# Re-ordering the first layer's steady-state attention loop: later rotary turns, split transposes and value projections, earlier score runs, and shifted input normalisation

A Trainium2 kernel in Tile, reviewed for correctness before it was run.

## The reference

~~~python
import numpy as np
import jax
import jax.numpy as jnp
def _softmax(x, axis=-1):
    return jax.nn.softmax(x, axis=axis)
def _gelu(x):
    return jax.nn.gelu(x, approximate=True)
def _silu(x):
    return jax.nn.silu(x)
def _sigmoid(x):
    return jax.nn.sigmoid(x)
def _layernorm(x, axis=-1, eps=1e-05):
    m = jnp.mean(x, axis=axis, keepdims=True)
    v = jnp.var(x, axis=axis, keepdims=True)
    return (x - m) / jnp.sqrt(v + eps)
def _scatter_add(tgt, idx, src, axis=0):
    return tgt.at[idx].add(src)
def _segment_sum(src, seg, n):
    return jax.ops.segment_sum(src, seg, n)
kernel_name = 'mk_prb_d2_jaxref_r4_e6f30c'
def setup_inputs(seed: int=0):
    np.random.seed(seed)
    _w = jnp.asarray
    def _L0_attn_setup():
        import jax, jax.numpy as jnp
        import numpy as np
        B, S, D = (2, 512, 256)
        H, L = (16, 64)
        ROPE_BASE = 10000.0
        def _rope_tables(seq_len, dim):
            inv_freq = 1.0 / ROPE_BASE ** (2.0 * jnp.arange(0, dim // 2, dtype=jnp.float32) / dim)
            pos = jnp.arange(seq_len, dtype=jnp.float32)
            ang = pos[:, None] * inv_freq[None, :]
            cos = jnp.cos(ang).reshape(1, seq_len, 1, dim // 2)
            sin = jnp.sin(ang).reshape(1, seq_len, 1, dim // 2)
            return (cos, sin)
        def _apply_rope(t, cos, sin):
            tr = t.reshape(*t.shape[:-1], -1, 2)
            x0, x1 = (tr[..., 0], tr[..., 1])
            out = jnp.concatenate([x0 * cos - x1 * sin, x0 * sin + x1 * cos], axis=-1)
            return out.reshape(t.shape)
        key = jax.random.key(seed)
        ks = jax.random.split(key, 5)
        scale = 0.03
        return {'x': jax.random.normal(ks[0], (B, S, D), dtype=jnp.float32), 'Wq': jax.random.normal(ks[1], (D, H * L), dtype=jnp.float32) * scale, 'bq': jnp.zeros((H * L,), dtype=jnp.float32), 'Wk': jax.random.normal(ks[2], (D, H * L), dtype=jnp.float32) * scale, 'bk': jnp.zeros((H * L,), dtype=jnp.float32), 'Wv': jax.random.normal(ks[3], (D, H * L), dtype=jnp.float32) * scale, 'bv': jnp.zeros((H * L,), dtype=jnp.float32), 'Wo': jax.random.normal(ks[4], (H * L, D), dtype=jnp.float32) * scale, 'bo': jnp.zeros((D,), dtype=jnp.float32)}
    _L0_attn_in = _L0_attn_setup()
    def _L0_ffn_setup():
        import jax, jax.numpy as jnp
        import numpy as np
        EPS = 1e-05
        key = jax.random.key(seed)
        kx, kw, kb = jax.random.split(key, 3)
        B, S, K, N = (8, 2048, 256, 256)
        x = jax.random.normal(kx, (B, S, K), dtype=jnp.float32)
        W = jax.random.normal(kw, (N, K), dtype=jnp.float32) * 0.02
        weight_scale = jnp.maximum(jnp.max(jnp.abs(W), axis=1, keepdims=True) / 127.0, EPS)
        weight_int8 = jnp.clip(jnp.round(W / weight_scale), -128, 127).astype(jnp.int8)
        bias = jax.random.normal(kb, (N,), dtype=jnp.float32) * 0.01
        return {'x': x, 'weight_int8': weight_int8, 'weight_scale': weight_scale, 'bias': bias}
    _L0_ffn_in = _L0_ffn_setup()
    def _L1_attn_setup():
        import jax, jax.numpy as jnp
        import numpy as np
        B, N, D, K = (2, 1024, 256, 64)
        key = jax.random.key(seed)
        k1, k2, k3 = jax.random.split(key, 3)
        return {'x': jax.random.normal(k1, (B, N, D), dtype=jnp.float32), 'compare_left': jax.random.normal(k2, (D, K), dtype=jnp.float32) * 0.05, 'compare_right': jax.random.normal(k3, (D, K), dtype=jnp.float32) * 0.05, 'threshold': jnp.zeros((1,), dtype=jnp.float32), 'gate_bias': jnp.zeros((1,), dtype=jnp.float32)}
    _L1_attn_in = _L1_attn_setup()
    def _L1_ffn_setup():
        import jax, jax.numpy as jnp
        import numpy as np
        DIM = 256
        def _reference_tuple_inner(x, W_r, W_k, W_v, mu_r, mu_k):
            B, T, C = x.shape
            x_prev = jnp.concatenate([jnp.zeros((B, 1, C), x.dtype), x[:, :-1, :]], axis=1)
            xr = mu_r * x + (1.0 - mu_r) * x_prev
            xk = mu_k * x + (1.0 - mu_k) * x_prev
            r = jax.nn.sigmoid(jnp.einsum('btc,dc->btd', xr, W_r))
            k = jnp.einsum('btc,dc->btd', xk, W_k)
            k_act = jnp.square(jax.nn.relu(k))
            out = r * jnp.einsum('btc,dc->btd', k_act, W_v)
            new_state = x[:, -1, :]
            return (out, new_state)
        key = jax.random.key(seed)
        ks = jax.random.split(key, 6)
        B, T, C = (8, 512, DIM)
        x = jax.random.normal(ks[0], (B, T, C), dtype=jnp.float32)
        s = 1.0 / np.sqrt(C)
        W_r = jax.random.uniform(ks[1], (C, C), jnp.float32, -s, s)
        W_k = jax.random.uniform(ks[2], (C, C), jnp.float32, -s, s)
        W_v = jax.random.uniform(ks[3], (C, C), jnp.float32, -s, s)
        mu_r = jax.random.uniform(ks[4], (C,), jnp.float32)
        mu_k = jax.random.uniform(ks[5], (C,), jnp.float32)
        return {'x': x, 'W_r': W_r, 'W_k': W_k, 'W_v': W_v, 'mu_r': mu_r, 'mu_k': mu_k}
    _L1_ffn_in = _L1_ffn_setup()
    _d = {'L0_attn_x': _L0_attn_in['x'], 'L0_attn_Wq': _L0_attn_in['Wq'], 'L0_attn_bq': _L0_attn_in['bq'], 'L0_attn_Wk': _L0_attn_in['Wk'], 'L0_attn_bk': _L0_attn_in['bk'], 'L0_attn_Wv': _L0_attn_in['Wv'], 'L0_attn_bv': _L0_attn_in['bv'], 'L0_attn_Wo': _L0_attn_in['Wo'], 'L0_attn_bo': _L0_attn_in['bo'], 'L0_ffn_weight_int8': _L0_ffn_in['weight_int8'], 'L0_ffn_weight_scale': _L0_ffn_in['weight_scale'], 'L0_ffn_bias': _L0_ffn_in['bias'], 'L1_attn_compare_left': _L1_attn_in['compare_left'], 'L1_attn_compare_right': _L1_attn_in['compare_right'], 'L1_attn_threshold': _L1_attn_in['threshold'], 'L1_attn_gate_bias': _L1_attn_in['gate_bias'], 'L1_ffn_W_r': _L1_ffn_in['W_r'], 'L1_ffn_W_k': _L1_ffn_in['W_k'], 'L1_ffn_W_v': _L1_ffn_in['W_v'], 'L1_ffn_mu_r': _L1_ffn_in['mu_r'], 'L1_ffn_mu_k': _L1_ffn_in['mu_k']}
    _x0 = _d['L0_attn_x']
    _d['L0_attn_x'] = jax.random.normal(jax.random.fold_in(jax.random.key(seed), 1), (8, 512, 256), dtype=_x0.dtype)
    del _x0
    return _d
def reference(L0_attn_x, L0_attn_Wq, L0_attn_bq, L0_attn_Wk, L0_attn_bk, L0_attn_Wv, L0_attn_bv, L0_attn_Wo, L0_attn_bo, L0_ffn_weight_int8, L0_ffn_weight_scale, L0_ffn_bias, L1_attn_compare_left, L1_attn_compare_right, L1_attn_threshold, L1_attn_gate_bias, L1_ffn_W_r, L1_ffn_W_k, L1_ffn_W_v, L1_ffn_mu_r, L1_ffn_mu_k):
    def _L0_attn_ref(x, Wq, bq, Wk, bk, Wv, bv, Wo, bo):
        import jax, jax.numpy as jnp
        import numpy as np
        B, S, D = (2, 512, 256)
        H, L = (16, 64)
        ROPE_BASE = 10000.0
        def _rope_tables(seq_len, dim):
            inv_freq = 1.0 / ROPE_BASE ** (2.0 * jnp.arange(0, dim // 2, dtype=jnp.float32) / dim)
            pos = jnp.arange(seq_len, dtype=jnp.float32)
            ang = pos[:, None] * inv_freq[None, :]
            cos = jnp.cos(ang).reshape(1, seq_len, 1, dim // 2)
            sin = jnp.sin(ang).reshape(1, seq_len, 1, dim // 2)
            return (cos, sin)
        def _apply_rope(t, cos, sin):
            tr = t.reshape(*t.shape[:-1], -1, 2)
            x0, x1 = (tr[..., 0], tr[..., 1])
            out = jnp.concatenate([x0 * cos - x1 * sin, x0 * sin + x1 * cos], axis=-1)
            return out.reshape(t.shape)
        b, s, _ = x.shape
        q = (x @ Wq + bq).reshape(b, s, H, L)
        k = (x @ Wk + bk).reshape(b, s, H, L)
        v = (x @ Wv + bv).reshape(b, s, H, L)
        cos, sin = _rope_tables(s, L)
        q = _apply_rope(q, cos, sin)
        k = _apply_rope(k, cos, sin)
        q = jnp.transpose(q, (0, 2, 1, 3))
        k = jnp.transpose(k, (0, 2, 1, 3))
        v = jnp.transpose(v, (0, 2, 1, 3))
        scores = jnp.einsum('bnqd,bnkd->bnqk', q, k) / jnp.sqrt(jnp.float32(L))
        causal = jnp.arange(s)[None, :] <= jnp.arange(s)[:, None]
        scores = jnp.where(causal, scores, -1000000000.0)
        attn = jax.nn.softmax(scores, axis=-1)
        attended = jnp.einsum('bnqk,bnkd->bnqd', attn, v)
        attended = jnp.transpose(attended, (0, 2, 1, 3)).reshape(b, s, H * L)
        return attended @ Wo + bo
    def _L0_ffn_ref(x, weight_int8, weight_scale, bias):
        import jax, jax.numpy as jnp
        import numpy as np
        EPS = 1e-05
        B, S, K = x.shape
        x2 = x.reshape(-1, K)
        x_scale = jnp.maximum(jnp.abs(x2).max() / 127.0, EPS)
        x_int8 = jnp.clip(jnp.round(x2 / x_scale), -128, 127).astype(jnp.int8)
        acc_i32 = jax.lax.dot_general(x_int8, weight_int8.T, dimension_numbers=(((1,), (0,)), ((), ())), preferred_element_type=jnp.int32)
        out = acc_i32.astype(jnp.float32) * x_scale * weight_scale.T
        out = out + bias
        return out.reshape(B, S, -1)
    def _L1_attn_ref(x, compare_left, compare_right, threshold, gate_bias):
        import jax, jax.numpy as jnp
        import numpy as np
        B, N, D, K = (2, 1024, 256, 64)
        dim = x.shape[-1]
        left = x @ compare_left
        right = x @ compare_right
        comparison = jnp.einsum('bik,bjk->bij', left, right) / jnp.sqrt(jnp.float32(dim))
        mask = (comparison > threshold).astype(x.dtype)
        gated = jax.nn.softmax(comparison + gate_bias, axis=-1)
        return mask * gated @ x
    def _L1_ffn_ref(x, W_r, W_k, W_v, mu_r, mu_k):
        import jax, jax.numpy as jnp
        import numpy as np
        DIM = 256
        def _reference_tuple_inner(x, W_r, W_k, W_v, mu_r, mu_k):
            B, T, C = x.shape
            x_prev = jnp.concatenate([jnp.zeros((B, 1, C), x.dtype), x[:, :-1, :]], axis=1)
            xr = mu_r * x + (1.0 - mu_r) * x_prev
            xk = mu_k * x + (1.0 - mu_k) * x_prev
            r = jax.nn.sigmoid(jnp.einsum('btc,dc->btd', xr, W_r))
            k = jnp.einsum('btc,dc->btd', xk, W_k)
            k_act = jnp.square(jax.nn.relu(k))
            out = r * jnp.einsum('btc,dc->btd', k_act, W_v)
            new_state = x[:, -1, :]
            return (out, new_state)
        return _reference_tuple_inner(x, W_r, W_k, W_v, mu_r, mu_k)[0]
    x = L0_attn_x
    xn = _layernorm(x, axis=-1)
    x = x + _L0_attn_ref(xn, L0_attn_Wq, L0_attn_bq, L0_attn_Wk, L0_attn_bk, L0_attn_Wv, L0_attn_bv, L0_attn_Wo, L0_attn_bo) + _L0_ffn_ref(xn, L0_ffn_weight_int8, L0_ffn_weight_scale, L0_ffn_bias)
    xn = _layernorm(x, axis=-1)
    x = x + _L1_attn_ref(xn, L1_attn_compare_left, L1_attn_compare_right, L1_attn_threshold, L1_attn_gate_bias) + _L1_ffn_ref(xn, L1_ffn_W_r, L1_ffn_W_k, L1_ffn_W_v, L1_ffn_mu_r, L1_ffn_mu_k)
    return x
_drawn_inputs = setup_inputs
def setup_inputs(seed=0):
    import zlib
    import numpy as np
    out = dict(_drawn_inputs(seed))
    spreads = {'L0_attn_bq': (0.0, 0.8),
     'L0_attn_bk': (0.0, 0.8),
     'L0_attn_bv': (0.0, 0.1),
     'L0_attn_bo': (0.0, 0.1)}
    factors = {'L0_attn_Wq': 5.069,
     'L0_attn_Wk': 4.985,
     'L0_ffn_bias': 3.717,
     'L1_ffn_W_r': 3.359,
     'L1_ffn_mu_r': 6.863}
    for name, (base, spread) in spreads.items():
        noise = np.random.default_rng([zlib.crc32(name.encode()), seed]).standard_normal(out[name].shape)
        drawn = base * np.exp(spread * noise) if base else spread * noise
        out[name] = jnp.asarray(drawn.astype(out[name].dtype))
    for name, factor in factors.items():
        out[name] = (out[name] * factor).astype(out[name].dtype)
    return out
~~~

## The kernel before

This version passed the check below.

~~~python
from contextlib import ExitStack
import concourse.bass as bass
import concourse.tile as tile
from concourse import mybir
from concourse.masks import make_causal_mask, make_identity
from concourse._compat import with_exitstack
F32 = mybir.dt.float32
BF16 = mybir.dt.bfloat16
I8 = mybir.dt.int8
AF = mybir.ActivationFunctionType
ALU = mybir.AluOpType
AX = mybir.AxisListType
PSUM = bass.MemoryType.PSUM
P = 128
B, S, D = 8, 512, 256
H, L = 16, 64
NT = S // P
NK = D // P
NG = H // 4
NP = H // 2
KC = 64
WARM = 13
LN_EPS = 1e-5
Q_EPS = 1e-5
MASKED = -8e9
BIG = 3.0e38
Q = 32
NH = NP // 4
UNITS = ((15,), (14, 0), (13, 1), (12, 2), (11, 3), (10, 4), (9, 5), (8, 6), (7,))
RUNS = (UNITS[0:2], UNITS[2:4], UNITS[4:6], UNITS[6:8], UNITS[8:9])
PLACE = {i: n for n, i in enumerate(i for us in UNITS for i in us)}
BIAS = 2 * S
TURNS = BIAS + 3 * NP
ROUND = 12582912.0
@with_exitstack
def two_layers(
    ctx: ExitStack, tc, x, turns, Wq, Wk, Wv, Wo, w8, rows, sides, second, gates, out,
):
    nc = tc.nc
    const = ctx.enter_context(tc.tile_pool(name="const", bufs=1))
    big = ctx.enter_context(tc.tile_pool(name="big", bufs=2))
    small = ctx.enter_context(tc.tile_pool(name="small", bufs=8))
    xpool = ctx.enter_context(tc.tile_pool(name="xpool", bufs=1))
    far = ctx.enter_context(tc.tile_pool(name="far", bufs=1, space=bass.MemoryType.DRAM))
    ps = ctx.enter_context(tc.tile_pool(name="ps", bufs=8, space=PSUM))
    def bank(name):
        return ps.tile([P, S], F32, tag="b", name=name)
    def whole(name, columns=S):
        t = big.tile([P, NK * (S + 1)], F32, tag="big", name=name)
        return t[:, : NK * columns].rearrange("p (k n) -> p k n", k=NK)
    def tokens(b):
        return x[b].rearrange("(t p) c -> p t c", p=P)
    def output_tile(name):
        return xpool.tile([P, NT, D], F32, tag="x1", name=name, bufs=3)
    x1_far = [far.tile([P, NT * D], F32, name=f"x1f_{b}") for b in range(B - 1)]
    xn_far = [far.tile([P, NK * S], F32, name=f"xnf_{b}") for b in range(B)]
    def load_x(b, parts=1):
        t = xpool.tile([P, NT, D], F32, tag="x", name=f"x_{b}")
        for h in range(parts):
            rows = slice(h * NT // parts, (h + 1) * NT // parts)
            nc.sync.dma_start(t[:, rows, :], tokens(b)[:, rows, :])
        return t
    cs = const.tile([P, TURNS], F32, name="cs")
    wqkv = [const.tile([P, NG, NK, 4 * L], F32, name=f"w{n}") for n in "qkv"]
    def load_group(which, g, n=1):
        nc.sync.dma_start(wqkv[which][:, g : g + n], (Wq, Wk, Wv)[which][:, g : g + n])
    x_next = [load_x(0, 2)]
    load_group(0, 0)
    load_group(1, 0)
    nc.sync.dma_start(cs, turns)
    load_group(0, 1)
    load_group(1, 1)
    load_group(2, 0, 2)
    load_group(1, 2, 2)
    ident = const.tile([P, P], F32, name="ident")
    make_identity(nc, ident)
    warm = bank("warm")
    for _ in range(WARM):
        nc.tensor.matmul(warm[:, :P], ident, ident, start=True, stop=True)
    cmask = const.tile([P, S], F32, name="cmask")
    nc.gpsimd.memset(cmask, 0.0)
    for j in range(4):
        own = cmask[j * Q : j * Q + Q, S - Q :]
        nc.gpsimd.affine_select(
            out=own, in_=own, compare_op=ALU.is_ge, fill=MASKED, base=0,
            pattern=[[-1, Q]], channel_multiplier=1,
        )
    mhalf = const.tile([P, NT], F32, name="mhalf")
    nc.gpsimd.memset(mhalf, -0.5)
    crl = const.tile([P, NK, 2 * KC], F32, name="crl")
    w2 = wqkv[1].rearrange("p g k n -> p (g k n)")[:, : 3 * NK * D].rearrange(
        "p (j k n) -> p j k n", j=3, k=NK
    )
    gs = const.tile([P, 2 * NK + 2], F32, name="gs")
    nmus = const.tile([P, 2 * NK], F32, name="nmus")
    tg = gs[:, 2 * NK :]
    w8b = const.tile([P, NK, D], BF16, name="w8b")
    rw = const.tile([P, 3, D], F32, name="rw")
    bob = rw[:, 1, :]
    xs = const.tile([P, 2], F32, name="xs")
    def load_second():
        nc.scalar.dma_start(crl, sides.rearrange("(k p) n -> p k n", p=P))
        nc.scalar.dma_start(gs, gates)
    def spread_second():
        nc.vector.tensor_scalar(crl[:, :, :KC], crl[:, :, :KC], 1.0 / D**0.5, None, ALU.mult)
        nc.vector.tensor_scalar(nmus, gs[:, : 2 * NK], -1.0, 1.0, ALU.mult, ALU.add)
    def statistics(src, name, parts=1, power=True):
        st = small.tile([P, NT, 6], F32, tag="st", name=f"st_{name}", bufs=2)
        mv = small.tile([P, NT, 2], F32, tag="mv", name=f"mv_{name}", bufs=2)
        ve = small.tile([P, NT], F32, tag="ve", name=f"ve_{name}", bufs=2)
        rstd = small.tile([P, NT], F32, tag="rstd", name=f"rstd_{name}", bufs=2)
        for h in range(parts):
            rows = slice(h * NT // parts, (h + 1) * NT // parts)
            for t in range(NT)[rows]:
                nc.vector.bn_stats(st[:, t, :], src[:, t, :])
            for t in range(NT)[rows]:
                nc.vector.bn_aggr(mv[:, t, :], st[:, t, :])
            if power:
                nc.vector.tensor_scalar(ve[:, rows], mv[:, rows, 1], LN_EPS, None, ALU.add)
                nc.gpsimd.tensor_tensor(rstd[:, rows], ve[:, rows], mhalf[:, rows], ALU.pow)
        if power:
            return mv, rstd
        def later():
            nc.vector.tensor_scalar(ve, mv[:, :, 1], LN_EPS, None, ALU.add)
            nc.gpsimd.tensor_tensor(rstd, ve, mhalf, ALU.pow)
            return mv, rstd
        return later
    def normalise(src, dst, stats, engine=None):
        mv, rstd = stats
        for t in range(NT):
            (engine or nc.vector).tensor_scalar(
                dst[:, t, :], src[:, t, :], mv[:, t, 0:1], rstd[:, t : t + 1],
                ALU.subtract, ALU.mult,
            )
    x1s = {}
    def fetch_output(b, dst):
        x1s[b] = dst
        nc.sync.dma_start(dst.rearrange("p t n -> p (t n)"), x1_far[b])
    def fetch_input(b, r):
        nc.sync.dma_start(r.rearrange("p a n -> p (a n)"), xn_far[b])
        return r
    def round_input(r):
        r = r.rearrange("p a n -> p (a n)")
        nc.gpsimd.tensor_scalar(r, r, xs[:, 1:2], ROUND, ALU.mult, ALU.add)
    def clip(r, xq):
        r = r.rearrange("p a n -> p (a n)")
        xq_ = xq.rearrange("p k n -> p (k n)")
        nc.vector.tensor_scalar(xq_, r, -ROUND, -128.0, ALU.add, ALU.max)
        nc.vector.tensor_scalar(xq_, xq_, 127.0, 127.0, ALU.min, ALU.min)
    def add_quantised(b, half, xq, u):
        rows = slice(2 * half, 2 * half + 2)
        acc = bank(f"acc_{b}_{half}").rearrange("p (j n) -> p j n", j=2)
        for j in range(2):
            tok = bass.ts(2 * half + j, P)
            for k in range(NK):
                nc.tensor.matmul(
                    acc[:, j, :], xq[:, k, tok], w8b[:, k, :], start=(k == 0), stop=(k == NK - 1)
                )
        u = u.rearrange("p (j n) -> p j n", j=2)
        for j in range(2):
            nc.vector.scalar_tensor_tensor(
                u[:, j, :], acc[:, j, :], xs[:, 0:1], rw[:, 0, :], ALU.mult, ALU.mult
            )
        nc.gpsimd.tensor_tensor(x1s[b][:, rows, :], x1s[b][:, rows, :], u, ALU.add)
    xns, xts, mixed, lr, pcs, sums = {}, {}, {}, {}, {}, {}
    def norm(b, dst):
        xns[b] = dst
        stats = statistics(x1s[b], f"b{b}")
        return lambda: normalise(x1s[b], dst, stats)
    def turn_input(b, dst):
        nc.vector.memset(dst[:, :, 0:1], 0.0)
        for k in range(NK):
            pb = bank(f"pyt_{b}_{k}")
            for t in range(NT):
                nc.tensor.transpose(
                    pb[:, bass.ts(t, P)], xns[b][:, t, bass.ts(k, P)], ident
                )
            nc.scalar.copy(dst[:, k, 1:], pb)
        xts[b] = dst
    def sides_of(b, one, two):
        pb = bank(f"plr_{b}")
        for k in range(NK):
            nc.tensor.matmul(
                pb, crl[:, k, :], xts[b][:, k, 1:], start=(k == 0), stop=(k == NK - 1)
            )
        nc.scalar.copy(one, pb)
        nc.sync.dma_start(two[:KC, :], one[KC:, :])
        nc.sync.dma_start(two[KC:, :], one[:KC, :])
        lr[b] = one, two
    first_sides = wqkv[0].rearrange("p g k n -> p (g k n)")[:, : 2 * S].rearrange(
        "p (t s) -> p t s", t=2
    )
    with ExitStack() as c0:
        c0.enter_context(tc.manual_schedule())
        def pool(name, bufs, **kw):
            return c0.enter_context(tc.tile_pool(name=name, bufs=bufs, **kw))
        work = pool("work", 1)
        qk = pool("qk", 4)
        prob = pool("prob", 4)
        attp = pool("att", 4)
        away = pool("away", 2, space=bass.MemoryType.DRAM)
        def line(name):
            return work.tile([P, S], F32, tag="w", name=name, bufs=2)
        wo = work.tile([P, NP, D], F32, name="wo")
        rest = {}
        def load_rest():
            rest[0] = work.tile([P, NK, D // 4], mybir.dt.int32, tag="xq", name="w8i")
            for dst, src in (
                (wo, Wo.rearrange("(c p) n -> p c n", p=P)),
                (rest[0], w8.rearrange("(k p) n -> p k n", p=P)),
                (rw, rows.to_broadcast([P, 3 * D]).rearrange("p (r n) -> p r n", r=3)),
            ):
                nc.scalar.dma_start(dst, src)
        def spread_rest():
            nc.vector.tensor_copy(w8b, rest.pop(0).bitcast(I8))
        xnT = {}
        amax = work.tile([P, B], F32, name="amax")
        normed, seen = {}, {}
        def look_at(b, power=True):
            xt = x_next.pop(0)
            seen[b] = xt, statistics(xt, f"a{b}", parts=2 if b == 0 else 1, power=power)
        def norm_input(b, engine=None):
            xt, stats = seen.pop(b)
            normalise(xt, xt, stats() if callable(stats) else stats, engine)
            normed[b] = xt
        def greatest_of(b):
            nc.vector.tensor_reduce(
                amax[:, b : b + 1], normed[b], AX.XY, ALU.max, apply_absolute_value=True
            )
        def prepare(b):
            norm_input(b)
            greatest_of(b)
        def keep_input(b):
            nc.sync.dma_start(xn_far[b], xnT[b].rearrange("p k n -> p (k n)"))
        def transpose_x(b):
            xn = normed.pop(b)
            xnT[b] = whole(f"xnT_{b}")
            for k in range(NK):
                pb = bank(f"pxt_{b}_{k}")
                for t in range(NT):
                    nc.tensor.transpose(
                        pb[:, bass.ts(t, P)], xn[:, t, bass.ts(k, P)], ident
                    )
                nc.scalar.copy(xnT[b][:, k, :], pb)
            if b > 0:
                keep_input(b)
        spread = {}
        def greatest():
            m = small.tile([P, 1], F32, tag="m", name="m", bufs=1)
            nc.vector.tensor_reduce(m, amax, AX.X, ALU.max)
            spread[0] = line("mm")[:, :P]
            nc.vector.tensor_copy(spread[0], m.to_broadcast([P, P]))
        def scale_of_x():
            pb = bank("pmax")
            nc.tensor.transpose(pb[:, :P], spread.pop(0), ident)
            g = small.tile([P, 1], F32, tag="g", name="g", bufs=1)
            nc.vector.tensor_reduce(g, pb[:, :P], AX.X, ALU.max)
            nc.vector.tensor_scalar(xs[:, 0:1], g, 1.0 / 127.0, Q_EPS, ALU.mult, ALU.max)
            nc.vector.reciprocal(xs[:, 1:2], xs[:, 0:1])
        atts = {}
        def fetch(b):
            x1s[b] = output_tile(f"x1_{b}")
            nc.sync.dma_start(x1s[b], tokens(b))
        def add_biases(b):
            for t in range(NT):
                nc.gpsimd.tensor_tensor(x1s[b][:, t, :], x1s[b][:, t, :], bob, ALU.add)
        products = {}
        def output_product(at, half):
            pw = bank(f"pw_{at}_{half}").rearrange("p (j n) -> p j n", j=2)
            for j in range(2):
                tok = bass.ts(2 * half + j, P)
                for p in range(4):
                    nc.tensor.matmul(
                        pw[:, j, :], atts[at, p][:, tok], wo[:, 4 * (at % NH) + p, :],
                        start=(p == 0), stop=(p == 3),
                    )
            products[at, half] = pw
        def add_output(at, half):
            b, g = divmod(at, NH)
            rows = slice(2 * half, 2 * half + 2)
            nc.vector.tensor_tensor(
                x1s[b][:, rows, :], products.pop((at, half)), x1s[b][:, rows, :], ALU.add
            )
            if g == NH - 1 and half == 1 and b < B - 1:
                nc.sync.dma_start(x1_far[b], x1s[b].rearrange("p t n -> p (t n)"))
        def finish(at):
            for half in range(2):
                output_product(at, half)
                add_output(at, half)
        heads_of, vs = {}, {}
        evicted, stores = {}, {}
        def project_qk(at, which):
            b, g = divmod(at, NG)
            w = wqkv[which]
            l, y = (
                prob.tile([P, 2, S], F32, tag="p", name=f"{tag}_{at}_{which}") if at == 1 else
                work.tile([P, 2, S], F32, tag=tag, name=f"{tag}_{at}_{which}", bufs=2) for tag in "ly"
            )
            for t in range(2):
                pb = bank(f"pq_{at}_{which}_{t}")
                for k in range(NK):
                    nc.tensor.matmul(
                        pb, w[:, g, k, bass.ts(t, P)], xnT[b][:, k, :],
                        start=(k == 0), stop=(k == NK - 1),
                    )
                bias = BIAS + which * NP + 2 * g + t
                nc.scalar.activation(l[:, t, :], pb, AF.Identity, bias=cs[:, bias : bias + 1])
            for n in range(4):
                nc.sync.dma_start(y[bass.ts(n ^ 1, Q)], l[bass.ts(n, Q)])
            evicted[at, which] = l, y
        def turn_qk(at, which):
            turn_own(at, which)
            turn_other(at, which)
        def times(dst, src, first):
            table = cs[:, first : first + S]
            nc.vector.tensor_tensor(
                dst, src, table[:, None, :].to_broadcast([P, 2, S]), ALU.mult
            )
        def turn_own(at, which):
            h = qk.tile([P, 2, S], F32, tag=f"h{which}", name=f"h_{at}_{which}")
            times(h, evicted[at, which][0], 0)
            heads_of[at, which] = h
        def turn_other(at, which, engine=None):
            _, y = evicted.pop((at, which))
            h = heads_of[at, which]
            times(y, y, S)
            (engine or nc.gpsimd).tensor_tensor(h, h, y, ALU.add)
        def project_v(at, halves=(0, 1)):
            b, g = divmod(at, NH)
            if 0 in halves:
                stores[at] = away.tile([4, P, NT * P], F32, tag="v", name=f"va_{at}")
            for half in halves:
                v = work.tile([P, 4, 2, P], F32, tag="v", name=f"v_{at}_{half}", bufs=2)
                for j in range(2):
                    pb = bank(f"pv_{at}_{half}_{j}")
                    for k in range(NK):
                        nc.tensor.matmul(
                            pb.rearrange("p (g n) -> p g n", g=2),
                            xnT[b][:, k, bass.ts(2 * half + j, P)],
                            wqkv[2][:, 2 * g : 2 * g + 2, k, :],
                            start=(k == 0), stop=(k == NK - 1),
                        )
                    nc.scalar.copy(v[:, :, j, :], pb.rearrange("p (r n) -> p r n", r=4))
                nc.sync.dma_start(
                    stores[at][:, :, half * 2 * P : half * 2 * P + 2 * P].rearrange("r p n -> p r n"),
                    v.rearrange("p r t n -> p r (t n)"),
                )
        def load_v(at):
            there = stores.pop(at)
            vs[at] = work.tile([P, 4, NT, P], F32, tag="vr", name=f"vr_{at}")
            for j in range(4):
                nc.sync.dma_start(
                    vs[at][j * Q : j * Q + Q].rearrange("p c t n -> p c (t n)"),
                    there[j].rearrange("(c k) n -> k c n", c=4),
                )
        scored, chances, turned, sums_of, weighed = {}, {}, {}, {}, {}
        def scores(at, run):
            for us in RUNS[run]:
                banks = [bank(f"sc_{at}_{us[0]}_{e}") for e in range(2)]
                col = 0
                for i in us:
                    n = Q * (i + 1)
                    scored[at, i] = [b[:, col : col + n] for b in banks]
                    for j in range(4):
                        q, k = (heads_of[2 * at + j // 2, which] for which in range(2))
                        for e in range(2):
                            rows = slice(e * L, e * L + L)
                            nc.tensor.matmul(
                                scored[at, i][e][j * Q : j * Q + Q, :],
                                q[rows, j % 2, bass.ts(i, Q)], k[rows, j % 2, :n],
                                start=True, stop=True,
                            )
                    col += n
        def soften(at, run):
            if at not in sums_of:
                sums_of[at] = [
                    small.tile([P, 2 * len(PLACE)], F32, tag=f"{n}16", name=f"{n}_{at}", bufs=2)
                    for n in ("nm", "sm", "rs")
                ]
            nm, sm, _ = sums_of[at]
            for us in RUNS[run]:
                if (at, run) == (last, 0):
                    p = qk.tile([P, 2, S], F32, tag="h0", name=f"p_{at}_{us[0]}")
                elif (at, run) == (0, len(RUNS) - 1):
                    p = work.tile([P, 2, S], F32, tag="xnl", name=f"p_{at}_{us[0]}")
                else:
                    p = prob.tile([P, 2, S], F32, tag="p", name=f"p_{at}_{us[0]}")
                col = 0
                for i in us:
                    n = Q * (i + 1)
                    chances[at, i] = p[:, :, col : col + n]
                    for e, sc in enumerate(scored.pop((at, i))):
                        c = 2 * PLACE[i] + e
                        nc.vector.tensor_tensor_reduce(
                            p[:, e, col : col + n], sc, cmask[:, S - n :], -1.0 / L**0.5, BIG,
                            ALU.add, ALU.min, nm[:, c : c + 1],
                        )
                        nc.scalar.activation(
                            p[:, e, col : col + n], p[:, e, col : col + n], AF.Exp,
                            bias=nm[:, c : c + 1], scale=-1.0, accum_out=sm[:, c : c + 1],
                        )
                    col += n
        def divide(at, run, on_act=False):
            _, sm, rs = sums_of[at]
            for us in RUNS[run]:
                first = 2 * PLACE[us[0]]
                which = slice(first, first + 2 * len(us))
                nc.vector.reciprocal(rs[:, which], sm[:, which])
                for i in us:
                    for e in range(2):
                        c = 2 * PLACE[i] + e
                        p = chances[at, i][:, e, :]
                        if on_act and us is RUNS[run][-1]:
                            nc.scalar.activation(p, p, AF.Copy, scale=rs[:, c : c + 1])
                        else:
                            nc.gpsimd.tensor_scalar(p, p, rs[:, c : c + 1], 1.0, ALU.mult, ALU.mult)
        def pitch(c):
            return NT * 4 - 4 * c - 1
        def turn(at, run):
            if at not in turned:
                turned[at] = [
                    prob.tile([P, 2, 4 * pitch(c) + 1, Q], F32, tag=f"t{c}", name=f"t_{at}_{c}", bufs=1)
                    for c in range(NT)
                ]
            for i in (i for us in RUNS[run] for i in us):
                p = chances.pop((at, i))
                for c in range(i // 4 + 1):
                    n = min(4, i + 1 - 4 * c)
                    at_ = i - 4 * c
                    nc.vector.transpose(
                        turned[at][c][:, :, at_ : at_ + (n - 1) * pitch(c) + 1 : pitch(c), :],
                        p[:, :, c * P : c * P + n * Q].rearrange("p e (c n) -> p e c n", n=Q),
                    )
        half = S // Q // 2
        by_turns = [0, *(i for n in range(1, half - 1) for i in (n, 2 * half - 1 - n)), half - 1, half, 2 * half - 1]
        def weigh(at):
            t = turned.pop(at)
            banks = [bank(f"av_{at}_{j}") for j in range(4)]
            for i in by_turns:
                c, m = divmod(i, 4)
                for j in range(4):
                    rows = slice(j * Q, j * Q + Q)
                    for e in range(2):
                        nc.tensor.matmul(
                            banks[j][e * L : e * L + L, i * Q :],
                            vs[at][rows, m, c, bass.ts(e, L)],
                            t[c][rows, e, m * pitch(c) + m : m * pitch(c) + NT * 4 - 4 * c, :],
                            start=(i == by_turns[0]), stop=(i == by_turns[-1]),
                        )
            weighed[at] = banks
        def keep_weighed(at):
            g = at % NH
            for j, av in enumerate(weighed.pop(at)):
                atts[at, j] = attp.tile([P, S], F32, tag="att", name=f"att_{at}_{j}")
                bv = BIAS + 2 * NP + 4 * g + j
                nc.scalar.activation(atts[at, j], av, AF.Identity, bias=cs[:, bv : bv + 1])
        cuts = {}
        def cut(pool_, shape, tag, n, length=NT * D):
            t = pool_.tile(shape, F32, tag=tag, name=f"cut_{tag}", bufs=1)
            axes = " ".join("abcd"[: len(shape) - 1])
            t = t.rearrange(f"p {axes} -> p ({axes})")
            cuts[tag] = [t[:, k * length : (k + 1) * length] for k in range(n)]
        def by_tokens(t):
            return t.rearrange("p (t n) -> p t n", t=NT)
        late = {}
        def fetch_late(b):
            if b < B - 1:
                tag, k = {2: ("vr", 0), 3: ("vr", 1), 4: ("t1", 0), 5: ("t1", 1), 6: ("t2", 0)}[b]
                fetch_output(b, by_tokens(cuts[tag][k]))
            if b > 2:
                late[b] = fetch_input(b, cuts["wo"][b % 2].rearrange("p (k n) -> p k n", k=NK))
        def round_late(b):
            round_input(late[b])
        def clip_late(b):
            xq = work.tile([P, NK, S], BF16, tag="xq", name=f"xq_{b}")
            clip(late.pop(b), xq)
            return xq
        def complete(b, xq):
            for half in range(2):
                add_quantised(b, half, xq, line(f"u_{b}_{half}"))
        def mix_before(b, s):
            mx = work.tile([P, NK, S], F32, tag="yl"[s], name=f"mix_{b}_{s}", bufs=2)
            for k in range(NK):
                nc.scalar.activation(
                    mx[:, k, :], xts[b][:, k, :S], AF.Copy,
                    scale=nmus[:, s * NK + k : s * NK + k + 1],
                )
            mixed[b, s] = mx
        def mix_own(b, s):
            mx = mixed[b, s]
            for k in range(NK):
                nc.vector.scalar_tensor_tensor(
                    mx[:, k, :], xts[b][:, k, 1:], gs[:, s * NK + k : s * NK + k + 1], mx[:, k, :],
                    ALU.mult, ALU.add,
                )
        def compare(b):
            one, two = lr.pop(b)
            es = [qk.tile([P, 2, S], F32, tag="h0", name=f"e_{b}_{n}") for n in range(2)]
            nm = small.tile([P, NT], F32, tag="nm4", name=f"nm4_{b}", bufs=2)
            nb = small.tile([P, NT], F32, tag="nb4", name=f"nb4_{b}", bufs=2)
            sm = small.tile([P, NT], F32, tag="sm4", name=f"sm4_{b}", bufs=2)
            rs = small.tile([P, NT], F32, tag="rs4", name=f"rs4_{b}", bufs=2)
            cs_ = [bank(f"c_{b}_{i}") for i in range(NT)]
            for i in range(NT):
                left, right = (one, two) if i % 2 == 0 else (two, one)
                rows = slice(i % 2 * KC, i % 2 * KC + KC)
                nc.tensor.matmul(
                    cs_[i], left[rows, bass.ts(i, P)], right[rows, :], start=True, stop=True
                )
            for i, c in enumerate(cs_):
                nc.vector.tensor_reduce(nm[:, i : i + 1], c, AX.X, ALU.max, negate=True)
                if i % 2:
                    two_ = slice(i - 1, i + 1)
                    nc.vector.tensor_scalar(
                        nb[:, two_], nm[:, two_], tg[:, 1:2], tg[:, 1:2], ALU.subtract, ALU.add
                    )
            for i, c in enumerate(cs_):
                e = es[i // 2][:, i % 2, :]
                nc.scalar.activation(
                    e, c, AF.Exp, bias=nb[:, i : i + 1], accum_out=sm[:, i : i + 1]
                )
                nc.vector.scalar_tensor_tensor(
                    e, c, tg[:, 0:1], e, ALU.is_gt, ALU.mult
                )
            nc.vector.reciprocal(rs, sm)
            pcs[b], sums[b] = es, rs
        def key(b):
            xk = mixed.pop((b, 1))
            kk = prob.tile([P, NK, S], F32, tag="p", name=f"kk_{b}")
            for m in range(NK):
                pb = bank(f"pk_{b}_{m}")
                for k in range(NK):
                    nc.tensor.matmul(
                        pb, w2[:, 1, k, bass.ts(m, P)], xk[:, k, :],
                        start=(k == 0), stop=(k == NK - 1),
                    )
                nc.scalar.activation(kk[:, m, :], pb, AF.Relu)
                nc.gpsimd.tensor_tensor(kk[:, m, :], kk[:, m, :], kk[:, m, :], ALU.mult)
            return kk
        def gate(b):
            xr = mixed.pop((b, 0))
            r = prob.tile([P, NT, D], F32, tag="p", name=f"gate_{b}")
            for half in range(2):
                pb = bank(f"pg_{b}_{half}").rearrange("p (j n) -> p j n", j=2)
                for j in range(2):
                    for k in range(NK):
                        nc.tensor.matmul(
                            pb[:, j, :], xr[:, k, bass.ts(2 * half + j, P)], w2[:, 0, k, :],
                            start=(k == 0), stop=(k == NK - 1),
                        )
                nc.scalar.activation(r[:, 2 * half : 2 * half + 2, :], pb, AF.Sigmoid)
            return r
        def value(b, half, r, kk):
            rows = slice(2 * half, 2 * half + 2)
            pb = bank(f"pvv_{b}_{half}").rearrange("p (j n) -> p j n", j=2)
            for j in range(2):
                for k in range(NK):
                    nc.tensor.matmul(
                        pb[:, j, :], kk[:, k, bass.ts(2 * half + j, P)], w2[:, 2, k, :],
                        start=(k == 0), stop=(k == NK - 1),
                    )
            nc.vector.tensor_tensor(r[:, rows, :], pb, r[:, rows, :], ALU.mult)
            nc.gpsimd.tensor_tensor(r[:, rows, :], r[:, rows, :], x1s[b][:, rows, :], ALU.add)
        def turn_chances(b):
            es = pcs.pop(b)
            pt = [qk.tile([P, 2, NT, P], F32, tag="h1", name=f"ptc_{b}_{n}") for n in range(2)]
            for i in range(NT):
                tr = bank(f"trc_{b}_{i}").rearrange("p (m n) -> p m n", m=NT)
                for m in range(NT):
                    nc.tensor.transpose(tr[:, m, :], es[i // 2][:, i % 2, bass.ts(m, P)], ident)
                if i % 2 == 0:
                    nc.scalar.copy(pt[i // 2][:, i % 2], tr)
                else:
                    nc.vector.tensor_copy(pt[i // 2][:, i % 2], tr)
            return pt
        def end(b, ats, pt, r, y):
            rs, xn = sums[b], xns[b]
            for at in ats:
                po = bank(f"po_{b}_{at}").rearrange("p (j n) -> p j n", j=2)
                for j in range(2):
                    for m in range(NT):
                        nc.tensor.matmul(
                            po[:, j, :], pt[at // 2][:, j, m, :], xn[:, m, :],
                            start=(m == 0), stop=(m == NT - 1),
                        )
                for j in range(2):
                    i = at + j
                    nc.vector.scalar_tensor_tensor(
                        y[:, i, :], po[:, j, :], rs[:, i : i + 1], r[:, i, :],
                        ALU.mult, ALU.add,
                    )
                    if b == B - 1:
                        nc.sync.dma_start(out[b].rearrange("(t p) c -> p t c", p=P)[:, i, :], y[:, i, :])
                if b < B - 1:
                    nc.sync.dma_start(
                        out[b].rearrange("(t p) c -> p t c", p=P)[:, at : at + 2, :], y[:, at : at + 2, :]
                    )
        last = B * NH - 1
        def project(at, which):
            for half in range(2):
                project_qk(2 * at + half, which)
        look_at(0)
        prepare(0)
        transpose_x(0)
        project_qk(0, 0)
        turn_own(0, 0)
        project_qk(0, 1)
        x_next.append(load_x(1))
        turn_other(0, 0)
        turn_own(0, 1)
        project_qk(1, 0)
        turn_other(0, 1)
        look_at(1, power=False)
        turn_own(1, 0)
        project_qk(1, 1)
        load_group(0, 2, 2)
        turn_own(1, 1)
        turn_other(1, 0, nc.vector)
        turn_other(1, 1, nc.vector)
        project_v(0)
        norm_input(1, nc.gpsimd)
        project_qk(2, 1)
        keep_input(0)
        load_group(2, 2, 2)
        scores(0, 0)
        soften(0, 0)
        turn_own(2, 1)
        scores(0, 1)
        project_qk(2, 0)
        soften(0, 1)
        divide(0, 0)
        turn_other(2, 1)
        turn_own(2, 0)
        greatest_of(1)
        turn(0, 0)
        divide(0, 1, on_act=True)
        turn_other(2, 0)
        project_qk(3, 1)
        load_v(0)
        scores(0, 2)
        project_qk(3, 0)
        soften(0, 2)
        transpose_x(1)
        turn_own(3, 1)
        divide(0, 2)
        turn_other(3, 1)
        turn(0, 1)
        scores(0, 3)
        project_v(1, (0,))
        soften(0, 3)
        scores(0, 4)
        soften(0, 4)
        project_v(1, (1,))
        turn_qk(3, 0)
        divide(0, 3, on_act=True)
        divide(0, 4)
        turn(0, 2)
        x_next.append(load_x(2))
        turn(0, 3)
        project(2, 1)
        at = 1
        scores(1, 0)
        turn(0, 4)
        soften(1, 0)
        weigh(0)
        keep_weighed(0)
        load_rest()
        load_second()
        fetch(0)
        turn_qk(4, 1)
        load_v(1)
        divide(1, 0)
        turn_qk(5, 1)
        scores(1, 1)
        soften(1, 1)
        turn(1, 0)
        divide(1, 1)
        project(2, 0)
        scores(1, 2)
        soften(1, 2)
        turn_qk(4, 0)
        turn(1, 1)
        divide(1, 2)
        nc.gpsimd.tensor_tensor(bob, bob, rw[:, 2, :], ALU.add)
        add_biases(0)
        project_v(2)
        scores(1, 3)
        soften(1, 3)
        turn_qk(5, 0)
        turn(1, 2)
        divide(1, 3)
        scores(1, 4)
        soften(1, 4)
        finish(0)
        turn(1, 3)
        project(3, 1)
        divide(1, 4)
        turn(1, 4)
        for at in range(2, last):
            b, g = divmod(at, NH)
            two = at + 2 <= last
            inputs = g == 1 and 1 <= b < B - 2
            clips = at in (last - 3, last - 2)
            if g == 0 and b < B - 1:
                fetch(b)
            if at == last - 3:
                scale_of_x()
            weigh(at - 1)
            if inputs:
                look_at(b + 2)
            turn_qk(2 * at + 2, 1)
            keep_weighed(at - 1)
            load_v(at)
            if clips:
                s_ = at - last + 3
                fetch_output(s_, output_tile(f"x1e_{s_}"))
                xnl = fetch_input(s_, work.tile([P, NK, S], F32, tag="xnl", name=f"xnl_{s_}"))
            if at == last - 2:
                first_norm = norm(0, xpool.tile([P, NT, D], F32, tag="x", name="yn_0"))
            scores(at, 0)
            scores(at, 1)
            soften(at, 0)
            project_qk(2 * at + 2, 0)
            soften(at, 1)
            turn_qk(2 * at + 3, 1)
            if at == 2:
                look_at(2)
            elif at == 4:
                spread_rest()
                spread_second()
            divide(at, 0)
            if at == last - 1:
                first_norm()
            project_qk(2 * at + 3, 0)
            if clips:
                round_input(xnl)
            turn(at, 0)
            divide(at, 1)
            turn_qk(2 * at + 2, 0)
            turn(at, 1)
            if at == 2 or inputs:
                prepare(b + 2 if inputs else 2)
            if clips:
                xq = work.tile([P, NK, S], BF16, tag="xq", name=f"xq_{s_}")
                clip(xnl, xq)
            if at == last - 1:
                turn_qk(2 * at + 3, 0)
            project_v(at + 1)
            if at == last - 1:
                break
            if g == 0 and b < B - 1:
                transpose_x(b + 1)
                if b + 2 < B:
                    x_next.append(load_x(b + 2))
            for run in (2, 3, 4):
                scores(at, run)
            soften(at, 2)
            soften(at, 3)
            divide(at, 2)
            turn(at, 2)
            soften(at, 4)
            turn_qk(2 * at + 3, 0)
            divide(at, 3)
            if clips:
                for half in range(2):
                    add_quantised(s_, half, xq, line(f"u_{s_}_{half}"))
            for half in range(2):
                output_product(at - 1, half)
            turn(at, 3)
            divide(at, 4)
            for half in range(2):
                add_output(at - 1, half)
            turn(at, 4)
            if two:
                project(at + 2, 1)
            if g == 0 and b < B - 1:
                add_biases(b)
            if at == last - 4:
                greatest()
        at = last
        for run in (2, 3):
            scores(at - 1, run)
            soften(at - 1, run)
        nc.sync.dma_start(w2, second.rearrange("j (k p) n -> p j k n", p=P))
        divide(at - 1, 2)
        turn(at - 1, 2)
        divide(at - 1, 3)
        scores(at - 1, 4)
        soften(at - 1, 4)
        output_product(at - 2, 0)
        scores(at, 0)
        soften(at, 0)
        add_output(at - 2, 0)
        divide(at - 1, 4)
        output_product(at - 2, 1)
        turn_input(0, whole("yt_0", S + 1))
        for s in (1, 0):
            mix_before(0, s)
        turn(at - 1, 3)
        turn(at - 1, 4)
        add_output(at - 2, 1)
        fetch(B - 1)
        divide(at, 0)
        scores(at, 1)
        soften(at, 1)
        weigh(at - 1)
        for s in (1, 0):
            mix_own(0, s)
        stats_1 = statistics(x1s[1], "b1")
        divide(at, 1)
        keep_weighed(at - 1)
        load_v(at)
        late[2] = fetch_input(2, work.tile([P, NK, S], F32, tag="xnl", name="xnl_2"))
        add_biases(B - 1)
        turn(at, 0)
        scores(at, 2)
        soften(at, 2)
        sides_of(0, first_sides[:, 0, :], first_sides[:, 1, :])
        turn(at, 1)
        divide(at, 2)
        scores(at, 3)
        soften(at, 3)
        for half in range(2):
            output_product(at - 1, half)
        turn(at, 2)
        divide(at, 3)
        for half in range(2):
            add_output(at - 1, half)
        scores(at, 4)
        soften(at, 4)
        turn(at, 3)
        divide(at, 4)
        kk = key(0)
        turn(at, 4)
        r = gate(0)
        round_late(2)
        weigh(at)
        xq = clip_late(2)
        keep_weighed(at)
        cut(work, [P, 4, NT, P], "vr", 2)
        fetch_late(2)
        cut(prob, [P, 2, 4 * pitch(0) + 1, Q], "t0", 3)
        xns[1] = by_tokens(cuts["t0"][1])
        normalise(x1s[1], xns[1], stats_1)
        for half in range(2):
            value(0, half, r, kk)
        compare(0)
        finish(at)
        for b in range(B):
            if b == 0:
                cut(prob, [P, 2, 4 * pitch(1) + 1, Q], "t1", 2)
                cut(prob, [P, 2, 4 * pitch(2) + 1, Q], "t2", 1)
                cut(work, [P, NP, D], "wo", 2)
            if b + 3 < B:
                fetch_late(b + 3)
            if b > 0:
                compare(b)
                kk = key(b)
            if b + 1 < B:
                turn_input(b + 1, whole(f"yt_{b + 1}", S + 1))
            if b > 0 and b + 2 < B:
                xq = clip_late(b + 2)
            if b + 1 < B:
                mix_before(b + 1, 1)
                mix_own(b + 1, 1)
            if b == 0:
                pt = turn_chances(b)
            else:
                r = gate(b)
            if b + 1 < B:
                sides_of(
                    b + 1, *(attp.tile([P, S], F32, tag="att", name=f"lr_{b + 1}_{n}") for n in range(2))
                )
            if b + 1 < B:
                mix_before(b + 1, 0)
            if b > 0:
                for half in range(2):
                    value(b, half, r, kk)
            if b + 3 < B:
                round_late(b + 3)
            if b > 0:
                pt = turn_chances(b)
            if b + 2 < B:
                complete(b + 2, xq)
            if b + 1 < B:
                mix_own(b + 1, 0)
            y = work.tile([P, NT, D], F32, tag="v", name=f"y_{b}", bufs=2)
            end(b, (0,), pt, r, y)
            if b + 2 < B:
                normal = norm(b + 2, by_tokens(cuts["t0"][(b + 2) % 3]))
            end(b, (2,), pt, r, y)
            if b + 2 < B:
                normal()
def _layouts(i):
    import numpy as np
    def groups(a):
        return np.asarray(a).reshape(NK, P, NG, 4 * L).transpose(1, 2, 0, 3)
    def heads(a, n):
        return np.asarray(a).reshape(n, H, L // 2, 2).transpose(0, 1, 3, 2).reshape(n, H * L)
    def cols(a):
        return np.asarray(a).reshape(-1, P).T
    def side(names, axis):
        return np.concatenate([np.asarray(i[n]) for n in names], axis=axis)
    angle = np.arange(S, dtype=np.float32)[None, :] * (
        np.float32(1.0)
        / np.float32(10000.0) ** (np.float32(2.0) * np.arange(L // 2, dtype=np.float32) / np.float32(L))
    )[:, None]
    return {
        "x": i["L0_attn_x"],
        "turns": np.concatenate(
            [np.tile(np.cos(angle), (4, 1)),
             np.tile(np.concatenate([-np.sin(angle), np.sin(angle)]), (2, 1)),
             cols(heads(i["L0_attn_bq"], 1)), cols(heads(i["L0_attn_bk"], 1)), cols(i["L0_attn_bv"])],
            axis=1,
        ),
        "Wq": groups(heads(i["L0_attn_Wq"], D)), "Wk": groups(heads(i["L0_attn_Wk"], D)),
        "Wv": groups(i["L0_attn_Wv"]), "Wo": i["L0_attn_Wo"],
        "w8": np.ascontiguousarray(np.asarray(i["L0_ffn_weight_int8"]).T).view(np.int32),
        "rows": np.concatenate(
            [np.asarray(i[n]).reshape(1, D) for n in ("L0_ffn_weight_scale", "L0_ffn_bias", "L0_attn_bo")],
            axis=1,
        ),
        "sides": side(("L1_attn_compare_left", "L1_attn_compare_right"), 1),
        "second": np.stack([np.asarray(i[f"L1_ffn_W_{n}"]).T for n in "rkv"]),
        "gates": np.concatenate(
            [cols(i["L1_ffn_mu_r"]), cols(i["L1_ffn_mu_k"]),
             np.tile(side(("L1_attn_threshold", "L1_attn_gate_bias"), 0).reshape(1, 2), (P, 1))],
            axis=1,
        ),
    }
def kernel(**inputs):
    import numpy as np
    import concourse.bacc as bacc
    from concourse.bass_utils import run_bass_kernel_spmd
    nc = bacc.Bacc("TRN2", target_bir_lowering=False, num_devices=1)
    arrays, args = {}, []
    for name, a in _layouts(inputs).items():
        a = np.ascontiguousarray(a)
        arrays[f"in_{name}"] = a
        args.append(
            nc.dram_tensor(f"in_{name}", a.shape, mybir.dt.from_np(a.dtype), kind="ExternalInput").ap()
        )
    args.append(nc.dram_tensor("out_0", (B, S, D), F32, kind="ExternalOutput").ap())
    with tile.TileContext(nc) as tc:
        two_layers(tc, *args)
    r = run_bass_kernel_spmd(nc, [arrays], core_ids=[0])
    return r.results[0]["out_0"]
~~~

## The change

The change evens out engine load in the loop over attention steps. The last query rotation of a step moves to the start of the next step. The value projection and the block transposes are split into halves that sit between the score runs, and part of the run-3 division goes to the Scalar engine. Statistics and normalisation of the next batch's input are spread over two steps, so the Vector engine has shorter bursts before each softmax.

~~~diff
--- before.py
+++ after.py
@@ -415,15 +415,15 @@
                         else:
                             nc.gpsimd.tensor_scalar(p, p, rs[:, c : c + 1], 1.0, ALU.mult, ALU.mult)
         def pitch(c):
             return NT * 4 - 4 * c - 1
-        def turn(at, run):
+        def turn(at, run, part=slice(None)):
             if at not in turned:
                 turned[at] = [
                     prob.tile([P, 2, 4 * pitch(c) + 1, Q], F32, tag=f"t{c}", name=f"t_{at}_{c}", bufs=1)
                     for c in range(NT)
                 ]
-            for i in (i for us in RUNS[run] for i in us):
+            for i in (i for us in RUNS[run][part] for i in us):
                 p = chances.pop((at, i))
                 for c in range(i // 4 + 1):
                     n = min(4, i + 1 - 4 * c)
                     at_ = i - 4 * c
@@ -698,18 +698,21 @@
         turn(1, 4)
         for at in range(2, last):
             b, g = divmod(at, NH)
             two = at + 2 <= last
-            inputs = g == 1 and 1 <= b < B - 2
             clips = at in (last - 3, last - 2)
             if g == 0 and b < B - 1:
                 fetch(b)
             if at == last - 3:
                 scale_of_x()
             weigh(at - 1)
-            if inputs:
-                look_at(b + 2)
+            if at > 2:
+                turn_qk(2 * at + 1, 0)
+            if at == 2 or g == 1 and 1 <= b < B - 2:
+                look_at(b + 1 + g)
             turn_qk(2 * at + 2, 1)
+            if g == 0 and 1 < b < B - 1:
+                prepare(b + 1)
             keep_weighed(at - 1)
             load_v(at)
             if clips:
                 s_ = at - last + 3
@@ -721,54 +724,54 @@
             scores(at, 1)
             soften(at, 0)
             project_qk(2 * at + 2, 0)
             soften(at, 1)
+            divide(at, 0)
             turn_qk(2 * at + 3, 1)
             if at == 2:
-                look_at(2)
+                prepare(2)
             elif at == 4:
                 spread_rest()
                 spread_second()
-            divide(at, 0)
-            if at == last - 1:
+            elif at == last - 1:
                 first_norm()
             project_qk(2 * at + 3, 0)
             if clips:
                 round_input(xnl)
             turn(at, 0)
             divide(at, 1)
             turn_qk(2 * at + 2, 0)
             turn(at, 1)
-            if at == 2 or inputs:
-                prepare(b + 2 if inputs else 2)
             if clips:
                 xq = work.tile([P, NK, S], BF16, tag="xq", name=f"xq_{s_}")
                 clip(xnl, xq)
             if at == last - 1:
                 turn_qk(2 * at + 3, 0)
-            project_v(at + 1)
-            if at == last - 1:
+                project_v(at + 1)
                 break
+            project_v(at + 1, (0,))
+            for run in (2, 3, 4):
+                scores(at, run)
+            soften(at, 2)
+            soften(at, 3)
+            project_v(at + 1, (1,))
             if g == 0 and b < B - 1:
                 transpose_x(b + 1)
                 if b + 2 < B:
                     x_next.append(load_x(b + 2))
-            for run in (2, 3, 4):
-                scores(at, run)
-            soften(at, 2)
-            soften(at, 3)
             divide(at, 2)
-            turn(at, 2)
+            turn(at, 2, slice(0, 1))
+            divide(at, 3, on_act=True)
+            turn(at, 2, slice(1, 2))
             soften(at, 4)
-            turn_qk(2 * at + 3, 0)
-            divide(at, 3)
             if clips:
                 for half in range(2):
                     add_quantised(s_, half, xq, line(f"u_{s_}_{half}"))
             for half in range(2):
                 output_product(at - 1, half)
-            turn(at, 3)
+            turn(at, 3, slice(0, 1))
             divide(at, 4)
+            turn(at, 3, slice(1, 2))
             for half in range(2):
                 add_output(at - 1, half)
             turn(at, 4)
             if two:
~~~

## The check

The check is the build for the chip, then a run in the instruction-level simulator with its race detector on. The run must end, and the outputs must be finite and agree with the reference within bounds. The ways it can end:

A. it passes
B. a data race: two accesses to the same memory (SBUF, PSUM or DRAM) that nothing orders, a PSUM bank conflict among them
C. a semaphore race: a wait that different increments can meet, or an increment or clear that is not ordered with a wait and can change what the wait sees
D. deadlock or hang: instructions wait on each other for ever, whether the build finds the cycle, the simulator stops, or the run times out
E. NaN or inf turns up in an output or on the way
F. wrong values: finite, but they differ from the reference by more than the check allows
G. a read of memory that was never written or still holds another tile's data, or an access out of bounds
H. the build refuses the kernel: no space, an operand or instruction that the hardware rules do not allow, or a check of the builder such as low-precision accumulation
I. the chip stops the program with an error

## The review, before the run

Constants: `NH = 2`, `last = 15`. The loop runs `at` = 2..14 and leaves through `break` at 14.

**Rotary turns.** `turn_qk(2*at+3, 0)` becomes `turn_qk(2*at + 1, 0)` one trip later, under `if at > 2`. Trip 2 needs head group 5, which is turned before the loop. Trip 14 turns 29 at its start and 31 in the exit branch. Every group is turned once, before the `scores` that read it. Safe.

**Slots of tags `l` and `y` (2 each).** At the end of a trip, (2at+3,0) is still unturned when `project(at + 2, 1)` writes two more, so three tiles want two slots.
- The Scalar eviction of (2at+5,1) waits for `turn_own(2at+3,0)` on Vector in the next trip.
- Ahead of that on Vector are only `add_output`, `turn(at,4)` and, once, `greatest`/`scale_of_x`. None of them needs the blocked eviction.
- At trip 12 `scale_of_x` needs PE to pass the `pq_27` matmuls. Those need banks only, and two held banks leave room for `pmax`.
- The passing version already issues scores 2, 3 and 4 (4+4+2 = 10 banks) ahead of `soften(at, 2)` with 8 banks. The Trainium skill's PSUM page gives 8 banks per partition. A slot may therefore wait on another engine's later instruction.

No cycle found.

**Tag `p` (4).** Runs 2 and 3 fill all four slots. `turn(at, 2, slice(0, 1))` frees one before `soften(at, 4)` writes. Safe.

**Split `turn`.** `RUNS[2]` and `RUNS[3]` hold two units each, so slices 0:1 and 1:2 cover them. Each `chances.pop` happens once, after its divide. Safe.

**`divide(at, 3, on_act=True)`.** The Scalar engine waits only for Vector reciprocals that depend on earlier work. The prologue already uses this form. Safe.

**Split `project_v`.** Half 0 creates `stores[at+1]` and half 1 fills it. `load_v` reads it in the next trip. Safe.

**Heads, `big`, `x`.** `h0` and `h1` have four slots for four live groups. `transpose_x(b+1)` still precedes the next `load_x` into the single `x` slot, and every `prepare` precedes its transpose. Safe.

**Input maxima: the place that deserves the least trust.** `prepare(b)` also runs `greatest_of(b)`, which is the only writer of `amax[:, b : b + 1]`. Nothing clears `amax`.
- Old order: batch 7 was prepared at `at = 11` (b=5, g=1, `inputs` true). The same trip ended with `if at == last - 4: greatest()`, and `last - 4 = 11`, so all eight columns were written.
- New order: trip 11 runs only `look_at(7)`. `if g == 0 and 1 < b < B - 1: prepare(b + 1)` prepares batches 3, 4, 5, 6 and 7 at trips 4, 6, 8, 10 and 12. Batch 7 is prepared at trip 12.
- `greatest()` still stands at the end of trip 11. `scale_of_x()` stands at the head of trip 12, before `prepare(7)`.

So `nc.vector.tensor_reduce(m, amax, AX.X, ALU.max)` reads eight columns when only 0..6 have been written. Both instructions are on Vector in written order, so nothing can bring the write forward. Dependency tracking cannot help, because the only producer comes after the read.

`amax` is its own untagged tile in a pool with one buffer, so column 7 holds no earlier data. The simulator has NaN there. If the maximum carries it, it passes through `m`, the transpose and `g` into `xs`, and then into every batch's quantised product. If the maximum dropped NaN, the scale would ignore batch 7 and might still agree with the reference.

No semaphore is written by hand, no new tile is added, and operand shapes are unchanged. The reported symptom may be the unwritten read or the NaN that follows. The fault itself is a read before the first write.

A 0.05, B 0.01, C 0.01, D 0.05, E 0.35, F 0.03, G 0.48, H 0.01, I 0.01

Forecast: G

## The result

The version read memory that it had not written, or went out of bounds.

~~~text
RuntimeError: Attempt to read data for sbuf tensor amax_159 (id: 21) accessed memory that's partially uninitialized
~~~

## The repair

A later version passed the same check. Against the failing version:

~~~diff
--- before.py
+++ after.py
@@ -710,7 +710,7 @@
             if at == 2 or g == 1 and 1 <= b < B - 2:
                 look_at(b + 1 + g)
             turn_qk(2 * at + 2, 1)
-            if g == 0 and 1 < b < B - 1:
+            if g == 0 and 1 < b < B - 2:
                 prepare(b + 1)
             keep_weighed(at - 1)
             load_v(at)
@@ -741,6 +741,8 @@
             divide(at, 1)
             turn_qk(2 * at + 2, 0)
             turn(at, 1)
+            if at == last - 4:
+                prepare(b + 2)
             if clips:
                 xq = work.tile([P, NK, S], BF16, tag="xq", name=f"xq_{s_}")
                 clip(xnl, xq)
~~~

## Why

**The fault.** `amax` is declared once as `amax = work.tile([P, B], F32, name="amax")`, eight columns, and nothing clears it. Column `b` is written only by `greatest_of(b)`, which `prepare(b)` calls; batch 1 calls it directly. The only reader is `greatest()`, through `nc.vector.tensor_reduce(m, amax, AX.X, ALU.max)`, which takes all eight columns.

`last = B * NH - 1 = 15`, so `if at == last - 4: greatest()` runs at the end of trip 11.

- Before the change, `inputs` was true at trip 11 (b = 5, g = 1). `prepare(b + 2 if inputs else 2)` therefore wrote column 7 earlier in that trip.
- After the change, all that trip 11 does for batch 7 is call `look_at(b + 1 + g)`, which is `look_at(7)`. That computes statistics and does not touch `amax`.
- The new `if g == 0 and 1 < b < B - 1:` admits b = 2..6, which are trips 4, 6, 8, 10 and 12. They prepare batches 3, 4, 5, 6 and 7, so column 7 is written in trip 12.

At the end of trip 11, columns 0 to 6 are written and column 7 is not. The reducing instruction and the late write are both Vector instructions, under `tc.manual_schedule()`, with the read written first. A dependency tracker can order a read behind an earlier producer, and column 7 has none. Seven written columns out of eight match the tool's words: "sbuf tensor amax_159 (id: 21) accessed memory that's partially uninitialized".

`scale_of_x()` also stands at the head of trip 12, ahead of `prepare(7)`. The quantiser's scale is thus fixed before the maximum of batch 7 has been taken.

**The repair.** Its two edits work together.

- `1 < b < B - 2` stops the deferred form at b = 5, so trip 12 no longer prepares batch 7.
- `if at == last - 4: prepare(b + 2)` prepares batch 7 in trip 11, after `turn(at, 1)`. That is where the older version did it. `look_at(7)` has already run in that trip, so `seen[7]` exists.

Now all eight columns are written before `greatest()`, and `transpose_x(7)` in trip 12 still finds `normed[7]`. Without the first edit, trip 12 would call `prepare(7)` again and `seen.pop(7)` would fail. This cures the fault: the maximum again covers every batch. A memset of `amax` to zero (not run) would silence the message but leave batch 7 out of the scale.

**What is unrelated.** The repair leaves the rest of the change alone: the late `turn_qk(2 * at + 1, 0)`, the split `turn` and `project_v`, the earlier score runs, and `on_act=True` for run 3. The repaired version passed with all of them.

**Not settled.** The message names the tensor, not the column or the instruction. Both follow from the code, which has one reader. The run does not show what the outputs would have been had the read been let through. Moving `greatest()` and `scale_of_x()` behind `prepare(7)` in trip 12 would also restore the order, but it was not run.

## On a chip

By the code it could do harm: the maximum would take in whatever column 7 of `amax` held, so a large leftover would coarsen the quantisation of every batch, while a small one would leave batch 7 out and clip its values if they exceed the others' maximum. What SBUF would actually hold there is not shown, so the size of the error, or whether it would be visible at all, is unknown.

## The review in hindsight

The forecast was right in letter and in cause. The deciding step was to list the trips on which each `prepare` now runs and set them against the fixed trip of the consumer: "`greatest()` still stands at the end of trip 11", while "Batch 7 is prepared at trip 12". It also noticed that `amax` is untagged in a pool with one buffer, so no older tile's data could stand in for the missing column, and that both instructions are on Vector in written order.

E was given 0.35, although the review had already found a plain read of a column without an earlier write. The reader takes the whole tile, so the access itself could be refused before any NaN reached an output, as it was.

Its other closings, on the `l` and `y` slots, the split `turn` and the split `project_v`, are borne out. The repaired version keeps those lines and passes.

## What to carry to other kernels

When a change moves a producer to a later loop trip, list the trip of every piece it writes, the last one above all, and compare it with each consumer pinned to a fixed trip such as `if at == last - 4`. A reduction over a tile filled column by column needs every column written earlier in the code, because dependency tracking cannot order a read behind a write that comes after it. Moving one stage of a two-stage preparation to a later trip moves that stage's side effects with it: here the statistics stayed in trip 11 while the write of the maximum moved with the normalisation.
